# A change to a kernel

A Trainium2 kernel in raw Bass. Each change is traced through the code before it is run; then its result is given, and at the end why.

## The inputs

From the reference program:

~~~python
kernel_name = 'mk_gnn_resnorm_d4_gnn_r16_f676d5'
~~~

The reference program's inputs, by name, type and shape:

~~~text
x: float32 [6250, 16]
src: int32 [200000]
dst: int32 [200000]
edge_attr_16: float32 [200000, 16]
edge_weight: float32 [200000]
edge_weight1: float32 [200000, 1]
L1_gnn_W_msg: float32 [16, 256]
L1_gnn_b_msg: float32 [256]
L1_gnn_W_attn: float32 [16, 256]
L1_gnn_b_attn: float32 [256]
L2_gnn_W: float32 [16, 16]
L2_gnn_b: float32 [16]
L3_gnn_eps1: float32 []
L3_gnn_w1a: float32 [16, 16]
L3_gnn_b1a: float32 [16]
L3_gnn_w1b: float32 [16, 16]
L3_gnn_b1b: float32 [16]
L3_gnn_eps2: float32 []
L3_gnn_w2a: float32 [16, 16]
L3_gnn_b2a: float32 [16]
L3_gnn_w2b: float32 [16, 16]
L3_gnn_b2b: float32 [16]
~~~

## The kernel

This version passes the check below. Parts that the changes do not touch are left out, as marked.

~~~python
import concourse.bass as bass
from concourse import mybir
from contextlib import ExitStack
P = 128
N, E, D = 6250, 200000, 16
U = 28
R = 14
A = U - R
G = 7
K = -(-E // (P * 2 * U)) * 2 * U
NB = -(-(N + 1) // P)
NN = P * NB
NG = K // U
AG = K // G
DD = D * D
TW = 2 * DD
BIG = 1e38
OOB = float(1 << 20)
POISON = 1e30
TINY = 1e-30
EPS = 1e-5
DC = 7
Q = 7
QW = Q * D
DW = DC * D
NCH = NB // DC
PB = 4
F = D + 1
FROM = (0, 6, 10)
NEW = (0, 6, 12, D)
CF = 6
CW = CF * F
HG = 4
assert NB % 2 == 1 and NB // 2 + 1 < NG // 2 and NB % DC == 0 and K % (2 * G) == 0 and NG >= NB and G * D == DW
CONT, BOTH, CONT_NEG, BOTH_NEG = range(4)
assert NB == Q * Q and PB * QW <= 512 and R <= 4 * PB and K % DW == 0
FP = mybir.dt.float32
BF = mybir.dt.bfloat16
HF = mybir.dt.float16
I32 = mybir.dt.int32
ALU = mybir.AluOpType
ACT = mybir.ActivationFunctionType
AX = mybir.AxisListType
def gnn_program(nc, x, src_in, dst_in, ew_in, ew1_in, ef_in, att_w, ident, dense_w, biases, eps, out):
    es = ExitStack()
    def sb(name, shape, dt=FP):
        return es.enter_context(nc.sbuf_tensor(name, shape, dt))
    def sem(name):
        return es.enter_context(nc.semaphore(name))
    def ring(name):
        return [sem(f"{name}_{i}") for i in range(2)]
    def dram(name, shape):
        return nc.dram_tensor(name, shape, FP).ap()
    with es:
# ... lines 55 to 58 left out
        quot_tab = nc.dram_tensor("quot_tab", (K, P), HF).ap()
        src = nc.dram_tensor("src_sorted", (P, K), I32).ap()
        dst = nc.dram_tensor("dst_sorted", (P + 2, K), I32).ap()
        ew, ew1, ef = dram("ew_sorted", (P, K)), dram("ew1_sorted", (P, K)), dram("ef_sorted", (P, K * F))
# ... lines 63 to 66 left out
        edgef = sb("edgef", [P, 3])
        resets = sb("resets", [P, 2, K])
        neg, keep = resets[:, 0, :], resets[:, 1, :]
        nidi = sb("nidi", [P, NG + 2], I32)
        nid = sb("nid", [P, NG + 2])
        pidx = sb("pidx", [P, NG])
        cle = sb("cle", [P, NG])
        clt = sb("clt", [P, NG])
        full = sb("full", [P, NB])
        endf = sb("endf", [P, NB])
        endi = sb("endi", [P, NB], I32)
        counti = sb("counti", [P, 2, Q], I32)
        count = sb("count", [P, 2, Q])
        rem = sb("rem", [P, K], BF)
        fcol = sb("fcol", [P, 5])
        fidx = sb("fidx", [P, 3], I32)
        diag = sb("diag", [P, 3, P])
        frow = sb("frow", [P, P])
        rows = sb("rows", [P, 4, P])
        flag = sb("flag", [P, 1], I32)
        place = sb("place", [P, NB])
        below = sb("below", [P, NB])
# ... lines 89 to 92 left out
        got_place = sb("got_place", [P, 1])
        tcol = sb("tcol", [P, 6])
        spot = sb("spot", [P, 3], I32)
        sidx = sb("sidx", [P, 2, U], I32)
        wts = sb("wts", [P, 2, U])
        msg = sb("msg", [P, 2, U, D])
        val = sb("val", [P, 2, U, D])
        run = sb("run", [P, 2, U, D])
        mring = sb("mring", [P, 2, U])
        pring = sb("pring", [P, 2], I32)
        parts = sb("parts", [P, NB, 3, D], BF)
        amask = sb("amask", [P, R, Q])
# ... lines 105 to 116 left out
        wide_buf = sb("wide_buf", [P, (G + 1) * 2 * DD + 2 * G * DD])
        bbuf = wide_buf[:, 0:(G + 1) * 2 * DD].rearrange("p (g t c) -> p g t c", t=2, c=DD)
        mbuf = wide_buf[:, (G + 1) * 2 * DD:].rearrange("p (a g c) -> p a g c", a=2, c=DD)
        amax = sb("amax", [P, 2, G, DD])
        smax = sb("smax", [P, G - 1, DD])
        st = sb("st", [P, 2, G, TW])
        stt = sb("stt", [P, 2, DD])
        ab = sb("ab", [P, 2, 2, P])
        slices = amax[:].rearrange("p a g c -> p (a g c)")[:, 0:2 * K].rearrange("p (a k) -> p a k", a=2).bitcast(I32)
        dsti = slices[:, 0, :]
        dstf = wide_buf[:, 0:K + 2]
        srci = slices[:, 1, :]
        raw = dbuf[:].rearrange("p a g c -> p (a g c)")
        quot = raw[:, 0:R * P].bitcast(HF)[:, 0:2 * R * P].rearrange("p (a e) -> p a e", a=2)
        picked = raw[:, R * P:R * P + R * QW].rearrange("p (r q c) -> p r q c", q=Q, c=D)
        quotT = raw[:, 0:(K // DW) * P // 2].bitcast(HF).rearrange("p (c q) -> p c q", q=P)
        flat = st[:].rearrange("p a g c -> p (a g c)")
        hot = [t[:, 0:Q * R * P // 2].bitcast(BF).rearrange("p (m e) -> p m e", m=Q)
               for t in (wide_buf, flat)]
        junk = sb("junk", [P, K])
        quotf = flat[:, 0:K]
        quot_src = flat[:, K:2 * K]
        compared = flat[:, 0:NG * P].rearrange("p (b q) -> p b q", b=NG)
        SW = DC * 2 * DD
        nodes = [t.rearrange("p (b t c) -> p b t c", t=2, c=DD) for t in
                 [wide_buf[:, i * SW:(i + 1) * SW] for i in range(2)] + [flat[:, i * SW:(i + 1) * SW] for i in range(2)]
# ... lines 143 to 146 left out
        got = sb("got", [P, NB, D])
        nt = sb("nt", [P, NB, D])
        nu = sb("nu", [P, NB, D])
        tT = nt[:].rearrange("p b c -> p (b c)")[:, 0:6 * P].rearrange("p (t q) -> p t q", q=P)
        cT = nu[:].rearrange("p b c -> p (b c)")[:, 0:6 * P].rearrange("p (t q) -> p t q", q=P)
        vT = sb("vT", [P, NCH, P])
        bd = sb("bd", [P, 5, DW])
        bias = sb("bias", [P, 5, D])
        epsb = sb("epsb", [P, 2])
        st1 = sb("st1", [P, NB])
        st2 = sb("st2", [P, NB])
        st3 = sb("st3", [P, NB])
        bad = sb("bad", [P, NB])
        ps = es.enter_context(nc.psum_tensor("ps", [P, 8, 512], FP))
        s_list = sem("s_list")
        s_const = sem("s_const")
        s_zero = sem("s_zero")
        s_copy = sem("s_copy")
# ... lines 165 to 185 left out
        s_iota = sem("s_iota")
        s_chain = sem("s_chain")
# ... lines 188 to 191 left out
        s_slice = ring("s_slice")
        s_pool = sem("s_pool")
        s_sp = sem("s_sp")
        s_idxr = sem("s_idxr")
        s_fixed = sem("s_fixed")
        s_node = [sem(f"s_node{i}") for i in range(4)]
        s_tail = sem("s_tail")
# ... lines 199 to 211 left out
        s_acted = sem("s_acted")
        s_ln = sem("s_ln")
        s_out = sem("s_out")
        NARROW = ("idx", "w", "quot", "hot", "pick", "read", "got", "mul", "act", "run", "put")
        narrow = {k: ring(f"n_{k}") for k in NARROW}
        a_idx = ring("a_idx")
        a_ef = ring("a_ef")
# ... lines 219 to 230 left out
        HALF = NG // 2
        AHALF = AG // 2
        block = es.enter_context(nc.Block())
        @block.sync
        def _(sp):
            def narrow_pass(n):
                q, done = narrow, n * HALF
                table = run_tab[n].rearrange("(p k) c -> p (k c)", p=P)
                def load(g, s):
                    sp.dma_start(sidx[:, s, :], src[:, bass.ds(g * U, U)]).then_inc(q["idx"][s], 16)
                    if n < 2:
                        sp.dma_start(wts[:, s, :], (ew, ew1)[n][:, bass.ds(g * U, U)]).then_inc(q["w"][s], 16)
                def load_quot(g, s):
                    sp.dma_start(quot[:, s, :], quot_tab.rearrange("k q -> (k q)")[bass.ds((g * U + A) * P, R * P)]
                                 .partition_broadcast(P)).then_inc(q["quot"][s], 16)
                def round_(j, more, more_quot):
                    for s in range(2):
                        sp.wait_ge(q["run"][s], done + j + 1)
                        sp.sem_inc(s_sp, 1)
                        sp.dma_start(table[:, bass.ds((2 * j + s) * (U * D), U * D)],
                                     run[:, s].rearrange("p u c -> p (u c)")).then_inc(q["put"][s], 16)
                        if more:
                            load(2 * j + 2 + s, s)
                        if more_quot or (more and s == 0):
                            sp.wait_ge(q["hot"][1 - s], done + j + 1 + s)
                            sp.sem_inc(s_sp, 1)
                            load_quot(2 * j + 3 + s, 1 - s)
                for s in range(2):
                    load(s, s)
                if n == 0:
                    sp.wait_ge(s_quots, 16)
                for s in range(2):
                    load_quot(s, s)
                sp.wait_ge(q["hot"][0], done + 1)
                load_quot(2, 0)
                with sp.Fori(0, HALF - 2) as j:
                    round_(j, True, True)
                round_(HALF - 2, True, False)
                round_(HALF - 1, False, False)
            def put_feat(i, tile):
                sp.wait_ge(s_feat, i)
                sp.dma_start(feat[i].rearrange("(p b) c -> p (b c)", p=P),
                             tile[:].rearrange("p b c -> p (b c)")).then_inc(s_feats, 16)
# ... lines 274 to 276 left out
                def load(g, s):
                    sp.dma_start(aidx[:, s, :], src[:, bass.ds(g * G, G)]).then_inc(a_idx[s], 16)
                    sp.dma_start(efs[:, s, :], features[:, bass.ds(g * (G * F), G * F)]).then_inc(a_ef[s], 16)
                def load_after(j, s):
                    sp.wait_ge(a_z[s], j)
                    sp.sem_inc(s_sp, 1)
                    load(2 * j + s, s)
                def put_states(j, s):
                    sp.wait_ge(a_st[s], j + 1)
                    sp.sem_inc(s_sp, 1)
                    for t in range(2):
                        sp.dma_start(states[t][:, bass.ds((2 * j + s) * G, G), :],
                                     st[:, s, :, t * DD:(t + 1) * DD]).then_inc(a_put[s], 16)
                def put_top(j, s):
                    sp.wait_ge(a_d[s], j + 1)
                    sp.sem_inc(s_sp, 1)
                    sp.dma_start(tops[:, bass.ds((2 * j + s) * DD, DD)], smax[:, 0, :]).then_inc(a_top, 16)
                def round_(j, more):
                    for s in range(2):
                        if more:
                            load_after(j + 2, s)
                        put_states(j, s)
                        put_top(j + s, 1 - s)
# ... lines 300 to 354 left out
        def _(pool):
            def rows_at(ap):
                return bass.IndirectOffsetOnAxis(ap=ap, axis=0)
            def gather(dest, table, idx):
                return pool.indirect_dma_start(dest, None, table, rows_at(idx))
            def scatter(table, idx, source, **kw):
                return pool.indirect_dma_start(table, rows_at(idx), source, None, **kw)
            def narrow_pass(n, table):
                q, done = narrow, n * HALF
                used = q["mul"] if n < 2 else q["run"]
                def round_(j, first):
                    for s in range(2):
                        pool.wait_ge(q["idx"][s], 16 * (done + j + 1))
                        if not first:
                            pool.wait_ge(used[s], done + j)
                        pool.sem_inc(s_pool, 1)
                        for u in range(A):
                            gather(msg[:, s, u, :], table, sidx[:, s, u:u + 1]).then_inc(q["got"][s], 16)
                        if n == 0:
                            pool.wait_ge(s_pidx[s], j + 1)
                            pool.sem_inc(s_pool, 1)
                            gather(slices[:, s, :], dst, pring[:, s:s + 1]).then_inc(s_slice[s], 16)
                if n == 0:
                    round_(0, True)
                with pool.Fori(1 if n == 0 else 0, HALF) as j:
                    round_(j, False)
                if n == 0:
                    pool.wait_ge(s_idxr, 1)
                for s in range(2):
                    pool.wait_ge(q["put"][s], 16 * (done + HALF))
                fixes = 2 * n if n == 0 else 2 * n + 5
                gather(lead[:], run_tab[n], fidx[:, 0:1]).then_inc(s_fixed, 16)
                pool.wait_ge(s_lead, n + (1 if n == 0 else 2))
                scatter(run_tab[n], fidx[:, 0:1], lead2[:]).then_inc(s_fixed, 16)
                pool.wait_ge(s_fixed, 16 * (fixes + 2))
                for b in range(NB):
                    gather(got[:, b, :], run_tab[n], endi[:, b:b + 1]).then_inc(s_node[n], 16)
            def attention():
                def fetch(j, s, first):
                    pool.wait_ge(a_idx[s], 16 * (j + 1))
                    if not first:
                        pool.wait_ge(a_z[s], j)
                    pool.sem_inc(s_pool, 1)
                    for k in range(G):
                        gather(hsrc[:, s, k, :], feat[1], aidx[:, s, k:k + 1]).then_inc(a_got[s], 16)
# ... lines 400 to 423 left out
            def one(table):
                return table.rearrange("p (k c) -> (p k) c", c=1)
# ... lines 426 to 444 left out
            pool.memset(bd[:], 0.0).then_inc(s_zero, 1)
            pool.memset(wsb[:], 0.0).then_inc(s_zero, 1)
            pool.memset(ones[:], 1.0).then_inc(s_zero, 1)
            pool.iota(nidi[:, 0:NG], [[1, NG]], base=0, channel_multiplier=NB).then_inc(s_iota, 1)
            pool.iota(nidi[:, NG:NG + 1], [[0, 1]], base=-1, channel_multiplier=K).then_inc(s_iota, 1)
            pool.iota(nidi[:, NG + 1:NG + 2], [[0, 1]], base=-1, channel_multiplier=AG).then_inc(s_iota, 1)
            pool.iota(counti[:, 0, :], [[1, Q]], base=0, channel_multiplier=Q).then_inc(s_iota, 1)
            pool.iota(counti[:, 1, :], [[1, Q]], base=0, channel_multiplier=0).then_inc(s_iota, 1)
            pool.wait_ge(s_copy, 16 * 4)
            pool.wait_ge(s_flag, 1)
# ... lines 455 to 465 left out
        def _(act):
            acted = [0]
            def asked(dest, source, func):
                acted[0] += 1
                act.wait_ge(s_asked, acted[0])
                nc.scalar.activation(dest, source, func).then_inc(s_acted, 1)
            def dense(i):
                act.wait_ge(s_dtr, i + 1)
                nc.scalar.activation(vT[0:DW, 0:PB, :], ps[0:DW, 0, 0:PB * P].rearrange("p (c q) -> p c q", q=P), ACT.Copy)
                nc.scalar.activation(vT[0:DW, PB:NCH, :], ps[0:DW, 1, 0:(NCH - PB) * P].rearrange("p (c q) -> p c q", q=P),
                                     ACT.Copy).then_inc(s_dcp, 1)
            def load_lists(src, dst, signal):
                act.dma_start(dsti, dst[1:P + 1, :]).then_inc(signal, 16)
                for c, (r, k) in enumerate(((0, K - 1), (0, 0), (2, 0))):
                    act.dma_start(edgei[:, c:c + 1], dst[r:r + P, k:k + 1], allow_slow_non_contiguous=True).then_inc(signal, 16)
                act.dma_start(srci, src).then_inc(signal, 16)
# ... lines 482 to 506 left out
            def tanh_round(j):
                for s in range(2):
                    act.wait_ge(q["mul"][s], j + 1)
                    nc.scalar.activation(val[:, s], val[:, s], ACT.Tanh).then_inc(q["act"][s], 1)
# ... lines 511 to 513 left out
            def copy_out(s, which, dest, lo, hi):
                return nc.scalar.activation(
                    dest[:, s, lo:hi, :].rearrange("p g (i o) -> p g i o", o=D),
                    ps[:, lo:hi, :].rearrange("p g (i t o) -> p g i t o", t=2, o=D)[:, :, :, which, :], ACT.Copy)
# ... lines 518 to 531 left out
            def weights(j, s):
                act.wait_ge(a_d[s], j + 1)
                nc.scalar.activation(bbuf[:, :, 0, :], dbuf[:, s], ACT.Exp).then_inc(a_exp[s], 1)
# ... lines 535 to 547 left out
            for c in range(NCH):
# ... lines 549 to 551 left out
                act.wait_ge(s_ln, c + 1)
                nc.scalar.activation(dbuf[:, c % 2, 0:DC, :], dbuf[:, c % 2, 0:DC, :], ACT.Exp, scale=-1.0).then_inc(s_acted, 1)
            asked(st3[:], st2[:], ACT.Sqrt)
            dense(0)
            asked(st3[:], st2[:], ACT.Sqrt)
            for i in range(1, 5):
                dense(i)
            asked(nu[:], nt[:], ACT.Exp)
            asked(st2[:], st1[:], ACT.Ln)
            asked(st3[:], st2[:], ACT.Sqrt)
        @block.tensor
        def _(pe):
# ... lines 564 to 575 left out
            def dense(i, w, v):
                pe.wait_ge(s_din, i + 1)
                for c in range(NCH):
                    last = nc.tensor.transpose(ps[0:DW, c // PB, (c % PB) * P:(c % PB + 1) * P],
                                               v[:, c * DC:(c + 1) * DC, :].rearrange("p b c -> p (b c)"), idm[:])
                last.then_inc(s_dtr, 1)
                pe.wait_ge(s_dcp, i + 1)
                for c in range(NCH):
                    last = nc.tensor.matmul(ps[:, 2 + c // PB, (c % PB) * DW:(c % PB + 1) * DW], vT[0:DW, c, :], bd[0:DW, w, :],
                                            start=True, stop=True)
                last.then_inc(s_dmm, 1)
            def narrow_pass(n):
                q, done = narrow, n * HALF
                pe.wait_ge(s_parts, n + 1)
                def fetch(j, s, first):
                    pe.wait_ge(q["hot"][s], done + j + 1)
                    if not first:
                        pe.wait_ge(q["read"][s], done + j)
                    for t in range(R):
                        for m in range(Q):
                            for part in range(3):
                                last = nc.tensor.matmul(
                                    ps[:, 4 * s + t // PB, (t % PB) * QW:(t % PB + 1) * QW].rearrange("p (q c) -> p q c", c=D),
                                    hot[s][:, m, t * P:(t + 1) * P], parts[:, m * Q:(m + 1) * Q, part, :],
                                    start=m == 0 and part == 0, stop=m == Q - 1 and part == 2)
                    last.then_inc(q["pick"][s], 1)
                if n == 0:
                    for s in range(2):
                        fetch(0, s, True)
                with pe.Fori(1 if n == 0 else 0, HALF) as j:
                    for s in range(2):
                        fetch(j, s, False)
# ... lines 608 to 628 left out
            def turn(j, s, k):
                for c in range(3):
                    last = nc.tensor.transpose(ps[0:CW, G, c * P:(c + 1) * P], z[:, s, k, FROM[c] * F:FROM[c] * F + CW], idm[:])
                last.then_inc(a_tr[s], 1)
# ... lines 633 to 668 left out
        def _(dve):
# ... lines 670 to 672 left out
            def link(ins):
                chained[0] += 1
                ins.then_inc(s_chain, 1)
                dve.wait_ge(s_chain, chained[0])
            def loop_start():
                looped[0] = 0
                dve.sem_clear(s_loop)
            def hold(ins):
                looped[0] += 1
                ins.then_inc(s_loop, 1)
                dve.wait_ge(s_loop, looped[0])
            def wide(ap):
                return ap.unsqueeze(2).to_broadcast([P, ap.shape[1], D])
            def everywhere(row):
                return row.unsqueeze(1).to_broadcast([P, NB, D])
            def tt(dest, a, b, op):
                return v.tensor_tensor(dest, a, b, op)
            asks = [0]
            def ask(ins):
                asks[0] += 1
                ins.then_inc(s_asked, 1)
                dve.wait_ge(s_acted, asks[0])
            def split(features):
                link(v.tensor_copy(parts[:, :, 0, :], features[:]))
                link(tt(nt[:], features[:], parts[:, :, 0, :], ALU.subtract))
                link(v.tensor_copy(parts[:, :, 1, :], nt[:]))
                link(tt(nt[:], nt[:], parts[:, :, 1, :], ALU.subtract))
                v.tensor_copy(parts[:, :, 2, :], nt[:]).then_inc(s_parts, 1)
            def dst_list(after):
                after(v.tensor_copy(dstf[:, 1:K + 1], dsti))
                after(v.tensor_copy(edgef[:], edgei[:]))
                after(v.tensor_copy(dstf[:, 0:1], edgef[:, 0:1]))
                after(v.tensor_copy(dstf[:, K + 1:K + 2], edgef[:, 2:3]))
            def sort():
                def q_start():
                    dve.sem_clear(q_chain)
                    sorted_[0] = 0
                def after(ins):
                    sorted_[0] += 1
                    ins.then_inc(q_chain, 1)
                    dve.wait_ge(q_chain, sorted_[0])
# ... lines 714 to 719 left out
                with dve.Fori(0, P) as r:
                    q_start()
                    dve.wait_ge(q_row, r * 16 + 16)
                    for b in range(NB):
                        after(v.tensor_scalar(junk[:], srci, nid[:, b:b + 1], 0.0, ALU.is_lt, ALU.add, accum_out=below[:, b:b + 1]))
                    tt(place[:], place[:], below[:], ALU.add).then_inc(q_rowu, 1)
                    dve.wait_ge(q_rowu, r + 1)
                dve.wait_ge(q_rowu, P)
# ... lines 728 to 767 left out
            link(v.tensor_scalar(srci, srcf, 1.0 / Q, None, ALU.mult))
            link(v.tensor_copy(quotf, srci))
            link(v.scalar_tensor_tensor(trial, quotf, -float(Q), srcf, ALU.mult, ALU.add))
            over = z[:].rearrange("p a g c -> p (a g c)")[:, 0:K]
            link(v.tensor_scalar(over, trial, Q - 0.5, None, ALU.is_gt))
            link(tt(quotf, quotf, over, ALU.add))
            link(v.tensor_scalar(over, trial, 0.0, None, ALU.is_lt))
            link(tt(quotf, quotf, over, ALU.subtract))
            v.scalar_tensor_tensor(rem[:], quotf, -float(Q), srcf, ALU.mult, ALU.add).then_inc(s_quot, 1)
            dve.wait_ge(s_quot, 2)
            for b in range(4):
# ... lines 779 to 790 left out
            link(v.tensor_copy(frow[:], ps[:, 4, 0:P]))
            link(v.tensor_copy(rows[:, 0:2, :], ps[:, 4, P:3 * P].rearrange("p (a q) -> p a q", q=P)))
            link(v.tensor_scalar(rows[:, 2:4, :], rows[:, 0:2, :], 1.0, BIG, ALU.subtract, ALU.mult))
            link(tt(compared, frow[:].unsqueeze(1).to_broadcast([P, NG, P]),
                    nid[:, 0:NG].unsqueeze(2).to_broadcast([P, NG, P]), ALU.is_le))
            link(v.tensor_reduce(pidx[:], compared, AX.X, ALU.add))
            link(v.tensor_scalar(pidx[:], pidx[:], 1.0, None, ALU.max))
            def next_slice(g, s):
                v.tensor_copy(pring[:, s:s + 1], pidx[:, bass.ds(g, 1)]).then_inc(s_pidx[s], 1)
            for s in range(2):
                next_slice(s, s)
# ... lines 802 to 804 left out
            link(v.memset(keep[:, 0:1], 0.0))
            link(v.tensor_scalar(neg, keep, 1.0, BIG, ALU.subtract, ALU.mult))
            link(v.tensor_scalar(junk[:], dstf[:, 1:K + 1], first, 0.0, ALU.is_equal, ALU.add, accum_out=fcol[:, 2:3]))
            link(tt(fidx[:, 0:1], fcol[:, 2:3], nid[:, NG:NG + 1], ALU.add))
            group_firsts = dstf[:, 1:K + 1].rearrange("p (g k) -> p g k", k=G)[:, :, 0]
            link(v.tensor_scalar(junk[:, 0:AG], group_firsts, first, 0.0, ALU.is_equal, ALU.add, accum_out=fcol[:, 3:4]))
            link(tt(fidx[:, 1:2], fcol[:, 3:4], nid[:, NG + 1:NG + 2], ALU.add))
            def narrow_pass(n):
                q, done = narrow, n * HALF
                most = n == 1
                mask = neg if most else keep
                def one_hots(j, s, first):
                    dve.wait_ge(q["quot"][s], 16 * (done + j + 1))
                    if not first:
                        dve.wait_ge(q["pick"][s], done + j)
                    for m in range(Q):
                        last = v.tensor_scalar(hot[s][:, m, :], quot[:, s, :], count[:, 0, m:m + 1], None, ALU.is_equal)
                    last.then_inc(q["hot"][s], 1)
                def pick(j, s):
                    hold(tt(amask[:], rem[:, bass.ds((2 * j + s) * U + A, R)].unsqueeze(2).to_broadcast([P, R, Q]),
                            count[:, 1, :].unsqueeze(1).to_broadcast([P, R, Q]), ALU.is_equal))
                    dve.wait_ge(q["pick"][s], done + j + 1)
                    for b in range(-(-R // PB)):
                        steps = min(PB, R - b * PB)
                        last = tt(picked[:, b * PB:b * PB + steps],
                                  ps[:, 4 * s + b, 0:steps * QW].rearrange("p (r q c) -> p r q c", q=Q, c=D),
                                  amask[:, b * PB:b * PB + steps].unsqueeze(3).to_broadcast([P, steps, Q, D]), ALU.mult)
                    last.then_inc(q["read"][s], 1)
                    dve.wait_ge(q["read"][s], done + j + 1)
                    hold(v.tensor_reduce(msg[:, s, A:U, :], picked.rearrange("p r q c -> p r c q"), AX.X, ALU.add))
                def round_(j, more, first):
                    loop_start()
                    for s in range(2):
                        g = 2 * j + s
                        if more or s == 0:
                            one_hots(j + s, 1 - s, first and s == 0)
                        pick(j, s)
                        hold(v.tensor_copy(mring[:, s, :], mask[:, bass.ds(g * U, U)]))
                        dve.wait_ge(q["got"][s], (done + j + 1) * (16 * A))
                        values = msg
                        if n < 2:
                            dve.wait_ge(q["w"][s], 16 * (done + j + 1))
                            tt(val[:, s], msg[:, s], wts[:, s, :].unsqueeze(2).to_broadcast([P, U, D]),
                               ALU.mult).then_inc(q["mul"][s], 1)
                            values = val
                            dve.wait_ge(q["act"][s] if n == 0 else q["mul"][s], done + j + 1)
                        if not first:
                            dve.wait_ge(q["put"][s], 16 * (done + j))
                        for c in range(D):
                            last = v.tensor_tensor_scan(run[:, s, :, c], mring[:, s, :], values[:, s, :, c], run[:, 1 - s, U - 1, c:c + 1],
                                                        ALU.add if most else ALU.mult, ALU.max if most else ALU.add)
                        last.then_inc(q["run"][s], 1)
                        dve.wait_ge(q["run"][s], done + j + 1)
                        if n == 0:
                            dve.wait_ge(s_slice[s], 16 * (j + 1))
                            node = nid[:, bass.ds(g, 1)]
                            hold(v.tensor_scalar(junk[:], slices[:, s, :], node, 0.0, ALU.is_le, ALU.add,
                                                 accum_out=cle[:, bass.ds(g, 1)]))
                            hold(v.tensor_scalar(junk[:], slices[:, s, :], node, 0.0, ALU.is_lt, ALU.add,
                                                 accum_out=clt[:, bass.ds(g, 1)]))
                            if more:
                                next_slice(g + 2, s)
                link(v.memset(run[:, 1, U - 1, :], 0.0))
                one_hots(0, 0, n == 0)
                if n == 0:
                    round_(0, True, True)
                with dve.Fori(1 if n == 0 else 0, HALF - 1) as j:
                    round_(j, True, False)
                round_(HALF - 1, False, False)
                if n == 0:
                    link(v.tensor_scalar(endf[:], pidx[:, 0:NB], -1.0, float(K), ALU.add, ALU.mult))
                    link(tt(endf[:], endf[:], cle[:, 0:NB], ALU.add))
                    link(v.tensor_scalar(endf[:], endf[:], -1.0, 0.0, ALU.add, ALU.max))
                    link(tt(full[:], clt[:, 0:NB], cle[:, 0:NB], ALU.is_lt))
                    link(v.tensor_scalar(st1[:], nid[:, 0:NB], float(N), None, ALU.is_ge))
                    link(tt(full[:], full[:], st1[:], ALU.max))
                    v.tensor_copy(endi[:], endf[:]).then_inc(s_idxr, 1)
                i = 0 if n == 0 else n + 1
                v.memset(tailT[:, 0:1], -BIG if most else 0.0).then_inc(s_tail, 1)
                dve.wait_ge(s_turn, i + 1)
                link(tt(tailT[:, 1:P], ps[0:D, 0, 0:P - 1], rows[0:D, CONT_NEG if most else CONT, 1:P], ALU.add if most else ALU.mult))
# ... lines 886 to 903 left out
                def mark(ins):
                    looped[0] += 1
                    ins.then_inc(s_loop, 1)
                    return looped[0]
                def need(count):
                    dve.wait_ge(s_loop, count)
                def outer(j, s, first=False):
                    dve.wait_ge(a_ef[s], 16 * (j + 1))
                    dve.wait_ge(a_got[s], (j + 1) * (16 * G))
                    if not first:
                        dve.wait_ge(a_tr[s], j * G)
                    tt(z[:, s].rearrange("p g (i f) -> p g i f", f=F),
                       efs[:, s].rearrange("p (g f) -> p g f", f=F).unsqueeze(2).to_broadcast([P, G, D, F]),
                       hsrc[:, s].unsqueeze(3).to_broadcast([P, G, D, F]), ALU.mult).then_inc(a_z[s], 1)
                def ring_copy(j, s):
                    return v.tensor_copy(aring[:, s], resets[:, :, bass.ds((2 * j + s) * G, G)])
                def running_max(j, s, k):
                    if k == 0:
                        dve.wait_ge(a_out[s], j * 2 + 1)
                    if k == HG:
                        dve.wait_ge(a_out[s], j * 2 + 2)
                    return mark(v.scalar_tensor_tensor(amax[:, s, k, :], amax[:, 1 - s, G - 1, :] if k == 0 else amax[:, s, k - 1, :],
                                                       aring[:, s, 0, k:k + 1], dbuf[:, s, k, :], ALU.add, ALU.max))
                def segment_max(s, k):
                    return mark(v.scalar_tensor_tensor(smax[:, k, :], amax[:, s, G - 1, :] if k == G - 2 else smax[:, k + 1, :],
                                                       aring[:, s, 0, k + 1:k + 2], amax[:, s, k, :], ALU.add, ALU.max))
                def last_difference(s):
                    tt(dbuf[:, s, G - 1, :], dbuf[:, s, G - 1, :], amax[:, s, G - 1, :], ALU.subtract)
                def differences(s, last):
                    need(last)
                    tt(dbuf[:, s, 0:G - 1, :], dbuf[:, s, 0:G - 1, :], smax[:], ALU.subtract)
                    v.scalar_tensor_tensor(dbuf[:, s, G, :], amax[:, 1 - s, G - 1, :], aring[:, s, 0, 0:1], smax[:, 0, :],
                                           ALU.add, ALU.subtract).then_inc(a_d[s], 1)
                def weighted(j, s):
                    dve.wait_ge(a_exp[s], j + 1)
                    tt(bbuf[:, 0:G, 1, :], mbuf[:, s], bbuf[:, 0:G, 0, :], ALU.mult).then_inc(a_w[s], 1)
                def rescaled(s):
                    return mark(tt(stt[:], st[:, 1 - s, G - 1, 0:2 * DD].rearrange("p (t c) -> p t c", t=2),
                                   bbuf[:, G, 0, :].unsqueeze(1).to_broadcast([P, 2, DD]), ALU.mult))
                def running_sum(s, k):
                    if k == 0:
                        return tt(st[:, s, 0, 0:2 * DD].rearrange("p (t c) -> p t c", t=2), stt[:], bbuf[:, 0, :, :], ALU.add)
                    return v.scalar_tensor_tensor(st[:, s, k, 0:2 * DD], st[:, s, k - 1, 0:2 * DD], aring[:, s, 1, k:k + 1],
                                                  bbuf[:, k, :, :].rearrange("p t c -> p (t c)"), ALU.mult, ALU.add)
                def maxima_turn(j, s, i):
                    return running_max(j, s, i) if i < G else segment_max(s, 2 * G - 2 - i)
# ... lines 950 to 1042 left out
                def sums(c):
                    dve.wait_ge(s_att[c], 32 * DC)
                    b = nodes[c % len(nodes)][:, :, 0, :]
                    v.tensor_scalar(b, b, TINY, None, ALU.max).then_inc(s_asked, 1)
# ... lines 1047 to 1062 left out
            def dense(dest, ins, b, relu):
                ins.then_inc(s_din, 1)
                products[0] += 1
                dve.wait_ge(s_dmm, products[0])
                for half, (lo, hi) in enumerate(((0, PB * DC), (PB * DC, NB))):
                    link(tt(dest[:, lo:hi, :], ps[:, 2 + half, 0:(hi - lo) * D].rearrange("p (b c) -> p b c", c=D),
                            bias[:, b, :].unsqueeze(1).to_broadcast([P, hi - lo, D]), ALU.add))
                if relu:
                    link(v.tensor_scalar(dest[:], dest[:], 0.0, None, ALU.max))
# ... lines 1072 to 1116 left out
def kernel(x, src, dst, edge_attr_16, edge_weight, edge_weight1, L1_gnn_W_msg, L1_gnn_b_msg, L1_gnn_W_attn,
# ... lines 1118 to 1122 left out
    def padded(a, rows, fill=0):
        a = np.asarray(a)
        return np.concatenate([a, np.full((rows - a.shape[0],) + a.shape[1:], fill, a.dtype)])
# ... lines 1126 to 1142 left out
    args = [nc.dram_tensor(f"in_{k}", v.shape, mybir.dt.from_np(v.dtype), kind="ExternalInput").ap() for k, v in arrays.items()]
    out = nc.dram_tensor("out", (NN, D), FP, kind="ExternalOutput").ap()
# ... lines 1145 to 1148 left out
~~~

## The check

Each version is built for the chip and then run in the instruction-level simulator with its race detector on. The run must end, and the outputs must be finite and agree with the reference within bounds. A version can fail by a data race, a semaphore race, a deadlock, NaN or inf, wrong values, a read of memory that it has not written, or a refusal by the build. The simulator fills memory that was never written with NaN and refuses most reads of bytes that still belong to an earlier tile. The race detector takes semaphore waits and drains, with what follows from them, as order. Queue order serves between TensorE's matmuls and transposes, except in the row-tile case below; on another engine it does not order a compute instruction's write after an earlier compute instruction's read, whatever the distance. It also counts as data races, when nothing orders them, two engines on one PSUM bank and 32-partition quadrant, reads included; two matmuls from different row tiles of one tiling mode into one bank and quadrant; and two Pool instructions in which different Q7 cores both read or both write the same 16 partitions, the cores being counted from each operand's start partition. A wait on an engine's compute instruction covers its earlier compute instructions. Most reads of SBUF or PSUM bytes last written under another tensor's name are refused, padding included.

## Change 1, to the kernel above

~~~diff
--- before.py
+++ after.py
@@ -3,8 +3,10 @@
 from contextlib import ExitStack
 P = 128
 N, E, D = 6250, 200000, 16
-U = 28
+U = 14
 R = 14
+TB = 2
+RB = R // TB
 A = U - R
 G = 7
 K = -(-E // (P * 2 * U)) * 2 * U
@@ -12,6 +14,8 @@
 NN = P * NB
 NG = K // U
 AG = K // G
+SL = (NB + 1) // 2
+NS = 2 * SL
 DD = D * D
 TW = 2 * DD
 BIG = 1e38
@@ -31,7 +35,7 @@
 CF = 6
 CW = CF * F
 HG = 4
-assert NB % 2 == 1 and NB // 2 + 1 < NG // 2 and NB % DC == 0 and K % (2 * G) == 0 and NG >= NB and G * D == DW
+assert NB % 2 == 1 and SL < NG // 2 and NB % DC == 0 and K % (2 * G) == 0 and NG % 2 == 0 and G * D == DW and R % TB == 0
 CONT, BOTH, CONT_NEG, BOTH_NEG = range(4)
 assert NB == Q * Q and PB * QW <= 512 and R <= 4 * PB and K % DW == 0
 FP = mybir.dt.float32
@@ -67,20 +71,19 @@
         edgef = sb("edgef", [P, 3])
         resets = sb("resets", [P, 2, K])
         neg, keep = resets[:, 0, :], resets[:, 1, :]
-        nidi = sb("nidi", [P, NG + 2], I32)
-        nid = sb("nid", [P, NG + 2])
-        pidx = sb("pidx", [P, NG])
-        cle = sb("cle", [P, NG])
-        clt = sb("clt", [P, NG])
+        nidi = sb("nidi", [P, NS + 2], I32)
+        nid = sb("nid", [P, NS + 2])
+        node_id = nid[:, 1:NS]
+        pidx = sb("pidx", [P, NS])
+        cle = sb("cle", [P, NS])
         full = sb("full", [P, NB])
-        endf = sb("endf", [P, NB])
+        endf = sb("endf", [P, NS])
         endi = sb("endi", [P, NB], I32)
         counti = sb("counti", [P, 2, Q], I32)
         count = sb("count", [P, 2, Q])
         rem = sb("rem", [P, K], BF)
         fcol = sb("fcol", [P, 5])
         fidx = sb("fidx", [P, 3], I32)
-        diag = sb("diag", [P, 3, P])
         frow = sb("frow", [P, P])
         rows = sb("rows", [P, 4, P])
         flag = sb("flag", [P, 1], I32)
@@ -93,8 +96,6 @@
         got_place = sb("got_place", [P, 1])
         tcol = sb("tcol", [P, 6])
         spot = sb("spot", [P, 3], I32)
-        sidx = sb("sidx", [P, 2, U], I32)
-        wts = sb("wts", [P, 2, U])
         msg = sb("msg", [P, 2, U, D])
         val = sb("val", [P, 2, U, D])
         run = sb("run", [P, 2, U, D])
@@ -119,6 +120,10 @@
         mbuf = wide_buf[:, (G + 1) * 2 * DD:].rearrange("p (a g c) -> p a g c", a=2, c=DD)
         amax = sb("amax", [P, 2, G, DD])
         smax = sb("smax", [P, G - 1, DD])
+        spare = smax[:].rearrange("p g c -> p (g c)")
+        vT = spare[:, 0:NCH * P].rearrange("p (c q) -> p c q", q=P)
+        diag = spare[:, NCH * P:(NCH + 3) * P].rearrange("p (a q) -> p a q", q=P)
+        wts = z[:].rearrange("p a g c -> p (a g c)")[:, 0:K]
         st = sb("st", [P, 2, G, TW])
         stt = sb("stt", [P, 2, DD])
         ab = sb("ab", [P, 2, 2, P])
@@ -136,7 +141,7 @@
         junk = sb("junk", [P, K])
         quotf = flat[:, 0:K]
         quot_src = flat[:, K:2 * K]
-        compared = flat[:, 0:NG * P].rearrange("p (b q) -> p b q", b=NG)
+        compared = flat[:, 0:NS * P].rearrange("p (b q) -> p b q", b=NS)
         SW = DC * 2 * DD
         nodes = [t.rearrange("p (b t c) -> p b t c", t=2, c=DD) for t in
                  [wide_buf[:, i * SW:(i + 1) * SW] for i in range(2)] + [flat[:, i * SW:(i + 1) * SW] for i in range(2)]
@@ -149,7 +154,6 @@
         nu = sb("nu", [P, NB, D])
         tT = nt[:].rearrange("p b c -> p (b c)")[:, 0:6 * P].rearrange("p (t q) -> p t q", q=P)
         cT = nu[:].rearrange("p b c -> p (b c)")[:, 0:6 * P].rearrange("p (t q) -> p t q", q=P)
-        vT = sb("vT", [P, NCH, P])
         bd = sb("bd", [P, 5, DW])
         bias = sb("bias", [P, 5, D])
         epsb = sb("epsb", [P, 2])
@@ -158,6 +162,7 @@
         st3 = sb("st3", [P, NB])
         bad = sb("bad", [P, NB])
         ps = es.enter_context(nc.psum_tensor("ps", [P, 8, 512], FP))
+        slot = [ps[:, 4 * s:4 * s + 4, :].rearrange("p b (t c) -> p (b t) c", c=P) for s in range(2)]
         s_list = sem("s_list")
         s_const = sem("s_const")
         s_zero = sem("s_zero")
@@ -192,6 +197,7 @@
         s_slice = ring("s_slice")
         s_pool = sem("s_pool")
         s_sp = sem("s_sp")
+        s_pe = sem("s_pe")
         s_idxr = sem("s_idxr")
         s_fixed = sem("s_fixed")
         s_node = [sem(f"s_node{i}") for i in range(4)]
@@ -212,7 +218,8 @@
         s_acted = sem("s_acted")
         s_ln = sem("s_ln")
         s_out = sem("s_out")
-        NARROW = ("idx", "w", "quot", "hot", "pick", "read", "got", "mul", "act", "run", "put")
+        s_wts = sem("s_wts")
+        NARROW = ("quot", "hot", "pick", "read", "mul", "act", "run", "put")
         narrow = {k: ring(f"n_{k}") for k in NARROW}
         a_idx = ring("a_idx")
         a_ef = ring("a_ef")
@@ -236,27 +243,21 @@
             def narrow_pass(n):
                 q, done = narrow, n * HALF
                 table = run_tab[n].rearrange("(p k) c -> p (k c)", p=P)
-                def load(g, s):
-                    sp.dma_start(sidx[:, s, :], src[:, bass.ds(g * U, U)]).then_inc(q["idx"][s], 16)
-                    if n < 2:
-                        sp.dma_start(wts[:, s, :], (ew, ew1)[n][:, bass.ds(g * U, U)]).then_inc(q["w"][s], 16)
                 def load_quot(g, s):
                     sp.dma_start(quot[:, s, :], quot_tab.rearrange("k q -> (k q)")[bass.ds((g * U + A) * P, R * P)]
                                  .partition_broadcast(P)).then_inc(q["quot"][s], 16)
-                def round_(j, more, more_quot):
+                def round_(j, more_first, more_second):
                     for s in range(2):
                         sp.wait_ge(q["run"][s], done + j + 1)
                         sp.sem_inc(s_sp, 1)
                         sp.dma_start(table[:, bass.ds((2 * j + s) * (U * D), U * D)],
                                      run[:, s].rearrange("p u c -> p (u c)")).then_inc(q["put"][s], 16)
-                        if more:
-                            load(2 * j + 2 + s, s)
-                        if more_quot or (more and s == 0):
+                        if (more_first, more_second)[s]:
                             sp.wait_ge(q["hot"][1 - s], done + j + 1 + s)
                             sp.sem_inc(s_sp, 1)
                             load_quot(2 * j + 3 + s, 1 - s)
-                for s in range(2):
-                    load(s, s)
+                if n < 2:
+                    sp.dma_start(wts, (ew, ew1)[n]).then_inc(s_wts, 16)
                 if n == 0:
                     sp.wait_ge(s_quots, 16)
                 for s in range(2):
@@ -361,23 +362,16 @@
                 return pool.indirect_dma_start(table, rows_at(idx), source, None, **kw)
             def narrow_pass(n, table):
                 q, done = narrow, n * HALF
-                used = q["mul"] if n < 2 else q["run"]
-                def round_(j, first):
+                def round_(j, first, slice_):
                     for s in range(2):
-                        pool.wait_ge(q["idx"][s], 16 * (done + j + 1))
-                        if not first:
-                            pool.wait_ge(used[s], done + j)
-                        pool.sem_inc(s_pool, 1)
-                        for u in range(A):
-                            gather(msg[:, s, u, :], table, sidx[:, s, u:u + 1]).then_inc(q["got"][s], 16)
-                        if n == 0:
+                        if slice_:
                             pool.wait_ge(s_pidx[s], j + 1)
                             pool.sem_inc(s_pool, 1)
                             gather(slices[:, s, :], dst, pring[:, s:s + 1]).then_inc(s_slice[s], 16)
                 if n == 0:
-                    round_(0, True)
-                with pool.Fori(1 if n == 0 else 0, HALF) as j:
-                    round_(j, False)
+                    round_(0, True, True)
+                    with pool.Fori(1, SL) as j:
+                        round_(j, False, True)
                 if n == 0:
                     pool.wait_ge(s_idxr, 1)
                 for s in range(2):
@@ -445,9 +439,9 @@
             pool.memset(bd[:], 0.0).then_inc(s_zero, 1)
             pool.memset(wsb[:], 0.0).then_inc(s_zero, 1)
             pool.memset(ones[:], 1.0).then_inc(s_zero, 1)
-            pool.iota(nidi[:, 0:NG], [[1, NG]], base=0, channel_multiplier=NB).then_inc(s_iota, 1)
-            pool.iota(nidi[:, NG:NG + 1], [[0, 1]], base=-1, channel_multiplier=K).then_inc(s_iota, 1)
-            pool.iota(nidi[:, NG + 1:NG + 2], [[0, 1]], base=-1, channel_multiplier=AG).then_inc(s_iota, 1)
+            pool.iota(nidi[:, 0:NS], [[1, NS]], base=-1, channel_multiplier=NB).then_inc(s_iota, 1)
+            pool.iota(nidi[:, NS:NS + 1], [[0, 1]], base=-1, channel_multiplier=K).then_inc(s_iota, 1)
+            pool.iota(nidi[:, NS + 1:NS + 2], [[0, 1]], base=-1, channel_multiplier=AG).then_inc(s_iota, 1)
             pool.iota(counti[:, 0, :], [[1, Q]], base=0, channel_multiplier=Q).then_inc(s_iota, 1)
             pool.iota(counti[:, 1, :], [[1, Q]], base=0, channel_multiplier=0).then_inc(s_iota, 1)
             pool.wait_ge(s_copy, 16 * 4)
@@ -554,8 +548,9 @@
             asked(st3[:], st2[:], ACT.Sqrt)
             dense(0)
             asked(st3[:], st2[:], ACT.Sqrt)
-            for i in range(1, 5):
-                dense(i)
+            for n in (2, 3):
+                dense(2 * n - 3)
+                dense(2 * n - 2)
             asked(nu[:], nt[:], ACT.Exp)
             asked(st2[:], st1[:], ACT.Ln)
             asked(st3[:], st2[:], ACT.Sqrt)
@@ -591,14 +586,16 @@
                     pe.wait_ge(q["hot"][s], done + j + 1)
                     if not first:
                         pe.wait_ge(q["read"][s], done + j)
-                    for t in range(R):
-                        for m in range(Q):
-                            for part in range(3):
-                                last = nc.tensor.matmul(
-                                    ps[:, 4 * s + t // PB, (t % PB) * QW:(t % PB + 1) * QW].rearrange("p (q c) -> p q c", c=D),
-                                    hot[s][:, m, t * P:(t + 1) * P], parts[:, m * Q:(m + 1) * Q, part, :],
-                                    start=m == 0 and part == 0, stop=m == Q - 1 and part == 2)
-                    last.then_inc(q["pick"][s], 1)
+                    pe.sem_inc(s_pe, 1)
+                    with pe.Fori(0, R // TB) as b:
+                        for i in range(TB):
+                            for m in range(Q):
+                                for part in range(3):
+                                    last = nc.tensor.matmul(
+                                        slot[s][:, bass.ds(b * TB + i, 1), 0:QW].rearrange("p a (q c) -> p (a q) c", c=D),
+                                        hot[s][:, m, bass.ds((b * TB + i) * P, P)], parts[:, m * Q:(m + 1) * Q, part, :],
+                                        start=m == 0 and part == 0, stop=m == Q - 1 and part == 2)
+                        last.then_inc(q["pick"][s], 1)
                 if n == 0:
                     for s in range(2):
                         fetch(0, s, True)
@@ -721,7 +718,7 @@
                     q_start()
                     dve.wait_ge(q_row, r * 16 + 16)
                     for b in range(NB):
-                        after(v.tensor_scalar(junk[:], srci, nid[:, b:b + 1], 0.0, ALU.is_lt, ALU.add, accum_out=below[:, b:b + 1]))
+                        after(v.tensor_scalar(junk[:], srci, node_id[:, b:b + 1], 0.0, ALU.is_lt, ALU.add, accum_out=below[:, b:b + 1]))
                     tt(place[:], place[:], below[:], ALU.add).then_inc(q_rowu, 1)
                     dve.wait_ge(q_rowu, r + 1)
                 dve.wait_ge(q_rowu, P)
@@ -791,8 +788,8 @@
             link(v.tensor_copy(frow[:], ps[:, 4, 0:P]))
             link(v.tensor_copy(rows[:, 0:2, :], ps[:, 4, P:3 * P].rearrange("p (a q) -> p a q", q=P)))
             link(v.tensor_scalar(rows[:, 2:4, :], rows[:, 0:2, :], 1.0, BIG, ALU.subtract, ALU.mult))
-            link(tt(compared, frow[:].unsqueeze(1).to_broadcast([P, NG, P]),
-                    nid[:, 0:NG].unsqueeze(2).to_broadcast([P, NG, P]), ALU.is_le))
+            link(tt(compared, frow[:].unsqueeze(1).to_broadcast([P, NS, P]),
+                    nid[:, 0:NS].unsqueeze(2).to_broadcast([P, NS, P]), ALU.is_le))
             link(v.tensor_reduce(pidx[:], compared, AX.X, ALU.add))
             link(v.tensor_scalar(pidx[:], pidx[:], 1.0, None, ALU.max))
             def next_slice(g, s):
@@ -805,10 +802,10 @@
             link(v.memset(keep[:, 0:1], 0.0))
             link(v.tensor_scalar(neg, keep, 1.0, BIG, ALU.subtract, ALU.mult))
             link(v.tensor_scalar(junk[:], dstf[:, 1:K + 1], first, 0.0, ALU.is_equal, ALU.add, accum_out=fcol[:, 2:3]))
-            link(tt(fidx[:, 0:1], fcol[:, 2:3], nid[:, NG:NG + 1], ALU.add))
+            link(tt(fidx[:, 0:1], fcol[:, 2:3], nid[:, NS:NS + 1], ALU.add))
             group_firsts = dstf[:, 1:K + 1].rearrange("p (g k) -> p g k", k=G)[:, :, 0]
             link(v.tensor_scalar(junk[:, 0:AG], group_firsts, first, 0.0, ALU.is_equal, ALU.add, accum_out=fcol[:, 3:4]))
-            link(tt(fidx[:, 1:2], fcol[:, 3:4], nid[:, NG + 1:NG + 2], ALU.add))
+            link(tt(fidx[:, 1:2], fcol[:, 3:4], nid[:, NS + 1:NS + 2], ALU.add))
             def narrow_pass(n):
                 q, done = narrow, n * HALF
                 most = n == 1
@@ -816,23 +813,19 @@
                 def one_hots(j, s, first):
                     dve.wait_ge(q["quot"][s], 16 * (done + j + 1))
                     if not first:
-                        dve.wait_ge(q["pick"][s], done + j)
+                        dve.wait_ge(q["pick"][s], (done + j) * RB)
                     for m in range(Q):
                         last = v.tensor_scalar(hot[s][:, m, :], quot[:, s, :], count[:, 0, m:m + 1], None, ALU.is_equal)
                     last.then_inc(q["hot"][s], 1)
                 def pick(j, s):
                     hold(tt(amask[:], rem[:, bass.ds((2 * j + s) * U + A, R)].unsqueeze(2).to_broadcast([P, R, Q]),
                             count[:, 1, :].unsqueeze(1).to_broadcast([P, R, Q]), ALU.is_equal))
-                    dve.wait_ge(q["pick"][s], done + j + 1)
-                    for b in range(-(-R // PB)):
-                        steps = min(PB, R - b * PB)
-                        last = tt(picked[:, b * PB:b * PB + steps],
-                                  ps[:, 4 * s + b, 0:steps * QW].rearrange("p (r q c) -> p r q c", q=Q, c=D),
-                                  amask[:, b * PB:b * PB + steps].unsqueeze(3).to_broadcast([P, steps, Q, D]), ALU.mult)
-                    last.then_inc(q["read"][s], 1)
+                    dve.wait_ge(q["pick"][s], (done + j + 1) * RB)
+                    tt(picked, slot[s][:, 0:R, 0:QW].rearrange("p r (q c) -> p r q c", c=D),
+                       amask[:].unsqueeze(3).to_broadcast([P, R, Q, D]), ALU.mult).then_inc(q["read"][s], 1)
                     dve.wait_ge(q["read"][s], done + j + 1)
                     hold(v.tensor_reduce(msg[:, s, A:U, :], picked.rearrange("p r q c -> p r c q"), AX.X, ALU.add))
-                def round_(j, more, first):
+                def round_(j, more, first, slice_=False, next_=False):
                     loop_start()
                     for s in range(2):
                         g = 2 * j + s
@@ -840,11 +833,9 @@
                             one_hots(j + s, 1 - s, first and s == 0)
                         pick(j, s)
                         hold(v.tensor_copy(mring[:, s, :], mask[:, bass.ds(g * U, U)]))
-                        dve.wait_ge(q["got"][s], (done + j + 1) * (16 * A))
                         values = msg
                         if n < 2:
-                            dve.wait_ge(q["w"][s], 16 * (done + j + 1))
-                            tt(val[:, s], msg[:, s], wts[:, s, :].unsqueeze(2).to_broadcast([P, U, D]),
+                            tt(val[:, s], msg[:, s], wts[:, bass.ds(g * U, U)].unsqueeze(2).to_broadcast([P, U, D]),
                                ALU.mult).then_inc(q["mul"][s], 1)
                             values = val
                             dve.wait_ge(q["act"][s] if n == 0 else q["mul"][s], done + j + 1)
@@ -855,30 +846,34 @@
                                                         ALU.add if most else ALU.mult, ALU.max if most else ALU.add)
                         last.then_inc(q["run"][s], 1)
                         dve.wait_ge(q["run"][s], done + j + 1)
-                        if n == 0:
+                        if slice_:
                             dve.wait_ge(s_slice[s], 16 * (j + 1))
-                            node = nid[:, bass.ds(g, 1)]
-                            hold(v.tensor_scalar(junk[:], slices[:, s, :], node, 0.0, ALU.is_le, ALU.add,
+                            hold(v.tensor_scalar(junk[:], slices[:, s, :], nid[:, bass.ds(g, 1)], 0.0, ALU.is_le, ALU.add,
                                                  accum_out=cle[:, bass.ds(g, 1)]))
-                            hold(v.tensor_scalar(junk[:], slices[:, s, :], node, 0.0, ALU.is_lt, ALU.add,
-                                                 accum_out=clt[:, bass.ds(g, 1)]))
-                            if more:
+                            if next_:
                                 next_slice(g + 2, s)
+                if n < 2:
+                    dve.wait_ge(s_wts, 16 * (n + 1))
                 link(v.memset(run[:, 1, U - 1, :], 0.0))
                 one_hots(0, 0, n == 0)
                 if n == 0:
-                    round_(0, True, True)
-                with dve.Fori(1 if n == 0 else 0, HALF - 1) as j:
-                    round_(j, True, False)
+                    round_(0, True, True, True, True)
+                    with dve.Fori(1, SL - 1) as j:
+                        round_(j, True, False, True, True)
+                    round_(SL - 1, True, False, True)
+                    with dve.Fori(SL, HALF - 1) as j:
+                        round_(j, True, False)
+                else:
+                    with dve.Fori(0, HALF - 1) as j:
+                        round_(j, True, False)
                 round_(HALF - 1, False, False)
                 if n == 0:
-                    link(v.tensor_scalar(endf[:], pidx[:, 0:NB], -1.0, float(K), ALU.add, ALU.mult))
-                    link(tt(endf[:], endf[:], cle[:, 0:NB], ALU.add))
-                    link(v.tensor_scalar(endf[:], endf[:], -1.0, 0.0, ALU.add, ALU.max))
-                    link(tt(full[:], clt[:, 0:NB], cle[:, 0:NB], ALU.is_lt))
-                    link(v.tensor_scalar(st1[:], nid[:, 0:NB], float(N), None, ALU.is_ge))
+                    link(v.tensor_scalar(endf[:], pidx[:], -1.0, float(K), ALU.add, ALU.mult))
+                    link(tt(endf[:], endf[:], cle[:], ALU.add))
+                    link(tt(full[:], endf[:, 0:NB], endf[:, 1:NS], ALU.is_lt))
+                    link(v.tensor_scalar(st1[:], node_id, float(N), None, ALU.is_ge))
                     link(tt(full[:], full[:], st1[:], ALU.max))
-                    v.tensor_copy(endi[:], endf[:]).then_inc(s_idxr, 1)
+                    v.tensor_scalar(endi[:], endf[:, 1:NS], -1.0, 0.0, ALU.add, ALU.max).then_inc(s_idxr, 1)
                 i = 0 if n == 0 else n + 1
                 v.memset(tailT[:, 0:1], -BIG if most else 0.0).then_inc(s_tail, 1)
                 dve.wait_ge(s_turn, i + 1)
~~~

### Trace

1. Hunks in order.
   - Constants: `U` 28→14, `TB=2`, `RB=7`, `SL`, `NS`, and a new assert.
   - `nidi`, `nid`, `pidx`, `cle` and `endf` get `NS`-based widths; `clt`, `diag`, `sidx` and `wts` go as tensors.
   - `vT` and `diag` become views of `smax`, `wts` a view of `z`, and `slot` a view of PSUM.
   - Semaphores: `s_pe` and `s_wts` come; rings `idx`, `w` and `got` go.
   - SP: one `wts` load in each of passes 0 and 1, no per-group `sidx` and `wts` loads.
   - Pool: row gathers go; slice gathers run `SL` rounds.
   - Iota base becomes -1. ACT `dense` loop is rewritten.
   - PE: a nested loop with dynamic PSUM output and `pick` incremented per trip.
   - DVE: `pick` counts, one PSUM read, slice rounds split off, new `endf`/`full`.

2. Constants. Old K: 200000/7168 rounds up to 28, times 56 = 1568. New K: 200000/3584 rounds up to 56, times 28 = 1568. NG=112, AG=224, HALF=56, NB=49, SL=25, NS=50, A=0. Assert: 25<56, 112 even, 1568%14=0, 14%2=0; 1568%112=0 also holds. `ACT` dense indices: n=2 gives 1, 2 and n=3 gives 3, 4, equal to `range(1, 5)`.

3. Sizes of the views. `smax` has 6·256=1536 floats; `vT` takes 896 and `diag` 384, so 1280, and the two are disjoint. `z` has at least 2·7·272=3808 floats by its use; `wts` takes 1568. `compared` takes 6400 of 7168 in `flat`. SBUF shrinks.

4. With A=0, who fills `msg`? `msg[:, s, A:U, :]` is now all 14 steps, written by the DVE `tensor_reduce` under `hold`. The removed `got` and `idx` waits guarded only Pool's row gathers. Before the next write of `msg[:, s]`, its readers are finished: for n<2 the product, through `q["mul"]` or `q["act"]`; for n≥2 the scans, through `q["run"]`. Every edge now uses the one-hot pick that formerly served 14 of each 28, with `quot` at (g·14)·128, length 1792; the last group g=111 ends at 1568·128, in bounds.

5. SP quotient loads. Initial loads are groups 0, 1, 2. Round j loads 2j+3 and 2j+4; j=53 gives 109, 110, and `round_(HALF - 2, True, False)` gives 111 by index 0 of the tuple. Waits `hot[1-s] >= done+j+1+s` are unchanged. Each ring receives 56 loads per pass, matching DVE's 16·(done+j+1).

6. PE loop. Seven trips with two steps each cover t=0..13. `slot[s]` is [P,16,128], so step t sits in bank 4s+t//4 at column (t%4)·128, and 112 columns fit inside one bank. Steps 4..7 are bank 4s+1, as before. Each 21-matmul group starts with `start` and closes before the next group in that bank. The Trainium skill says `first_mm` clears bits and not data, so finished steps in the same bank survive.

7. `pick` counts. Each `fetch` adds 7. DVE waits (done+j+1)·7 before reading and (done+j)·7 before rewriting `hot[s]`; round 0 wants 7, round 30 wants 217, round 55 of pass 0 wants 392, and pass 1 starts at 392. PE waits `read[s] >= done+j` before overwriting. Can an early increment meet the read wait? All seven come from in-order PE matmuls, so the seventh means every step is done.

8. The single DVE read. `slot[s][:, 0:R, 0:QW]` spans four banks of side s with one PSUM operand. The Trainium skill allows a multi-bank read in one instruction and at most one PSUM tensor input for VectorE; the other operand is `amask` in SBUF. Free dims are 14, 7, 16, three as before. PE meanwhile writes the other four banks. The unused 16 columns per step are never read. The output merge `p (a q) c` has a of size 1, so strides 16 and 1 describe it; dynamic offsets b·2+i are register-affine like the others.

9. Slice rounds. Initial `next_slice` serves 0 and 1; rounds 0..23 serve up to 2·23+1+2=49. Pool runs j=0..24, waiting `s_pidx[s] >= j+1`; DVE waits `s_slice[s] >= 16(j+1)` for j=0..24 (0, Fori 1..23, then 24). Remaining rounds are Fori 25..54 and 55. `cle` columns 0..49 are all written before `endf`. The next gather into `slices[s]` follows the `hold` on its readers, since `next_slice` comes after it.

10. Are the indices right? `nid[:, i]` is 49p+i-1; `node_id` is columns 1..49, node 49p+b. `endf[:, i]` = (pidx-1)·1568+cle, the number of edges with destination ≤ that node. Node -1 gives pidx clamped to 1 and count 0. `full` tests count(node-1)<count(node), nonempty exactly as intended; `endi` is max(count-1, 0). Values below 2^24 are exact. The K and AG iota columns moved to NS and NS+1, and both printed readers moved too. Uses of `nid` in left-out lines cannot be checked.

11. `wts` waits. `s_wts` reaches 16 in pass 0 and 32 in pass 1; DVE waits `16 * (n + 1)`. SP issues the second load only after pass 0's `run` waits, which follow DVE's first wait, so no mixing. In pass 0 the `wts` readers finish through `mul` and `act` before DVE reuses `z` in attention.

12. May the first load overwrite `z` still in use? `over` is `z[0:K]`, used by DVE until `quotf` is corrected. SP issues `dma_start(wts, ...)` before `sp.wait_ge(s_quots, 16)`, so that wait does not order it. Order must come from SP's left-out lines before `narrow_pass(0)`: if SP itself writes `quot_tab` there, it has waited for DVE work later than the `over` uses, which are all linked. If another queue writes it, SP may have waited only for the sort. The issuer of that DMA is left out (kernel), so this stays open.

13. The second load. SP's last `put_states` waits `a_st`, which follows from sums, exponentials, matmuls and transposes of the last `z`, so the attention users in print are past. Left-out attention tails may use `z` again and cannot be read.

14. `smax` reuse. `diag` is setup only in the printed order, ahead of attention. `vT` is written by ACT after `s_dtr`, hence after DVE's `s_din`, after attention. The last `tops` DMA reads `smax`; its completion is needed to consume `tops`, in left-out lines. All views keep one tensor name, so no foreign-name read arises.

15. Weighing. Counts, bounds, PSUM banks and formulas close. The riskiest access is the pass-0 `wts` DMA into `z`. For its ordering against `over`, the printed lines give only that the `s_quots` wait comes later, with nothing shown to make the race certain. A data race is the leading alternative. The forecast is a pass, with moderate confidence.

Verdict before the run: it passes the check (chance of passing: 62 in 100).

### Result

The version failed with a data race.

~~~text
RaceCondition: Single-core race (core 0)
WRITE(z) without proper synchronization with prior op WRITE(z) that updates s_wts to 16, but this WRITE only waited on s_wts >= 0. The prior op is SDMA packets on HWDGE queue of SP (qSPDynamicHW) engines 0,1,2,3,4,5,6,7,8,9,10,11,12,13,14,15 (#4 on engine 0).
Prior Instruction I-116 :  SP DMACopy out=[dt.float32@z_set:[[3808, 128], [1, 1568]]] in=[dt.float32@ew_sorted_set:[[1568, 128], [1, 1568]]] queue=qSPDynamicHW mode=Copy oob_is_err=True cce_op=AluOpType.bypass single_packet=False ant_dge_precooked=True  update:S[s_wts]+=16
Current Instruction I-4307 : DVE TensorScalarPtr wait:S[s_chain]>=11 out=[dt.float32@z_set:[[3808, 128], [1, 1568]]] in=[dt.float32@junk_set:[[1568, 128], [1, 1568]], 6.5] op0=AluOpType.is_gt reverse0=False op1=AluOpType.bypass reverse1=False apply_transpose=False is_tensor_scalar_addr=False is_scalar_tensor_tensor=False is_tensor_tensor_scan=False negate_second_output=False  update:S[s_chain]++1
~~~

## Trying a fix

Step 12 found this: I-116 is SP's pass-0 `wts` load, I-4307 DVE's later `over` write (`Q - 0.5`, 6.5) into the same 1568 columns of `z`. SP needs an order after that; `s_pidx[0]`, raised behind the linked `over` uses, gives one in print, unlike `s_quots`.

~~~diff
--- before.py
+++ after.py
@@ -257,4 +257,6 @@
                             sp.sem_inc(s_sp, 1)
                             load_quot(2 * j + 3 + s, 1 - s)
+                if n == 0:
+                    sp.wait_ge(s_pidx[0], 1)
                 if n < 2:
                     sp.dma_start(wts, (ew, ew1)[n]).then_inc(s_wts, 16)
~~~

The first increment of `s_pidx[0]` follows every linked use of `over`, so the load can no longer overlap them. The next increment comes after DVE's `s_wts` wait, hence after SP's wait, so it cannot race. DVE reaches `next_slice` before it needs `wts` or a pass-0 quotient load, so no cycle shows in print. Left-out uses of `z` or `smax`, and faults hidden behind this early one, are the remaining risk. Chance of passing: 71 in 100.

The patched version passed the check.

The pass confirms that `sp.wait_ge(s_pidx[0], 1)` orders the pass-0 load behind the last use of `over`, and that no second fault shows; the patched version was not run on a chip. The patch cures the fault. It gives up that load's overlap with DVE's setup, including the `compared` and `pidx` lines, which do not touch `z`. It also holds back the first quotient loads, which stand behind the new wait in SP's program. A wait for `s_quot` at 1, raised by the `rem[:]` write, would also order the load after the printed uses of `over`, without those later lines.

## Why change 1 failed

The rule comes from the check: overlapping writes by a DMA queue and DVE need an order through semaphores. The Trainium skill's DMA page gives the completion semaphore as the ordering an author has, and DVE's first printed wait on it stands later, in `narrow_pass`. Before the change the early loads filled `sidx` and `wts`, tensors of their own that no printed setup line uses.

A chip could be harmed too: comparison flags left over weights would give wrong values, and weights landing over flags would spoil `quotf`. Not run on a chip.

The trace in hindsight. Step 12 reached the right place and noted that the `s_quots` wait does not order the load. It then left open whether an earlier SP wait might supply the order, and step 15 turned that open question into a pass. The printed code leaned the other way: the load is the pass's first SP instruction and carries no wait of its own, and the `s_quots` wait behind it suggests that the quotient table need not be finished when SP gets there. DVE's side was printed as well: `over` is written under `link`, with no `s_wts` wait until `narrow_pass`.

Step 11 said that the `wts` readers finish before DVE "reuses `z` in attention"; it considered the later user and not the earlier one. The recounted figures in steps 2, 5, 7 and 9 hold, and the patched version passed with them unchanged.

To carry over. When a dedicated tensor becomes a view of a shared buffer, check that the DMA filling it is ordered after every earlier user of those bytes, and read the issuing queue's waits before the load, not after it.
